# A change to a kernel

A Trainium2 kernel in raw Bass. Each change is traced through the code before it is run; then its result is given, and at the end why.

## The inputs

From the reference program:

~~~python
kernel_name = 'mk_gnn_resnorm_d2_gnn_r16_1a518b'
~~~

The reference program's inputs, by name, type and shape:

~~~text
x: float32 [6250, 128]
src: int32 [106250]
dst: int32 [106250]
edge_attr_32: float32 [106250, 32]
edge_type_2: int32 [106250]
edge_type_8: int32 [106250]
edge_weight: float32 [106250]
L0_gnn_Wq: float32 [128, 128]
L0_gnn_Wk: float32 [128, 128]
L0_gnn_Wv: float32 [128, 128]
L0_gnn_rel_q: float32 [2, 128]
L0_gnn_rel_k: float32 [2, 128]
L0_gnn_rel_v: float32 [2, 128]
L0_gnn_Wt: float32 [32, 128]
L0_gnn_bt: float32 [128]
L0_gnn_Wd1: float32 [2, 64]
L0_gnn_bd1: float32 [64]
L0_gnn_Wd2: float32 [64, 8]
L0_gnn_bd2: float32 [8]
L0_gnn_decay_scale: float32 [8]
L0_gnn_c_mag: float32 []
L0_gnn_hyp_beta: float32 [8]
L0_gnn_logit_alpha: float32 [8]
L0_gnn_Wo: float32 [128, 128]
L0_gnn_bo: float32 [128]
L0_gnn_g1: float32 [128]
L0_gnn_be1: float32 [128]
L0_gnn_g2: float32 [128]
L0_gnn_be2: float32 [128]
L0_gnn_Wf1: float32 [128, 512]
L0_gnn_bf1: float32 [512]
L0_gnn_Wf2: float32 [512, 128]
L0_gnn_bf2: float32 [128]
L1_gnn_task_embedding: float32 [128]
L1_gnn_W_src: float32 [128, 128]
L1_gnn_b_src: float32 [128]
L1_gnn_W_dst: float32 [128, 128]
L1_gnn_b_dst: float32 [128]
L1_gnn_edge_emb: float32 [8, 128]
L1_gnn_att: float32 [4, 32]
L1_gnn_W_out: float32 [128, 128]
L1_gnn_b_out: float32 [128]
L1_gnn_norm_w: float32 [128]
L1_gnn_norm_b: float32 [128]
L1_gnn_W_film: float32 [128, 256]
L1_gnn_b_film: float32 [256]
~~~

## The kernel

This version passes the check below. Parts that the changes do not touch are left out, as marked.

~~~python
import math
from contextlib import ExitStack
import numpy as np
import concourse.bass as bass
from concourse import mybir
F32 = mybir.dt.float32
BF16 = mybir.dt.bfloat16
I32 = mybir.dt.int32
ALU = mybir.AluOpType
ACT = mybir.ActivationFunctionType
AX = mybir.AxisListType
ET = mybir.EngineType
P = 128
# ... lines 14 to 26 left out
RQ = 16
# ... lines 28 to 35 left out
    def __init__(self, sem, per, credit=0):
        self.sem, self.per, self.credit = sem, per, credit
# ... lines 38 to 40 left out
    def __init__(self, eng, sem, base=0):
        self.eng, self.sem, self.base, self.n = eng, sem, base, 0
# ... lines 43 to 50 left out
def apart(eng, passed):
# ... lines 52 to 57 left out
class Sizes:
    def __init__(self, n_nodes, n_tiles):
        self.n = n_nodes
        self.tiles = n_tiles
# ... lines 62 to 67 left out
        self.etiles = self.steps // (P // 2)
        self.joins = math.ceil((self.etiles + self.nb - 1) / JB) * JB
# ... lines 70 to 84 left out
            nodes1(nc, k, w1)
class Kept:
    def __init__(self, nc, ctx, io, sz):
        self.io, self.sz = io, sz
        S, nbp = sz.steps, sz.nbp
        def sb(name, shape, dt=F32):
            return ctx.enter_context(nc.sbuf_tensor(name, shape, dt))
        self.tile_block = sb("tile_block", [2, S], I32)
        self.iden = sb("iden", [P, P])
        self.iota = sb("iota_f", [P, P])
        self.part = sb("part", [P, 1])
        self.wd1 = sb("wd1", [RB + 5, 2 * HID])
# ... lines 97 to 103 stand in the diff
        self.big = sb("big", [P, max(3 * nbp * W1, nbp * (256 + W0))])
        self.qm = self.big[:, 0:nbp * 256].rearrange("p (b c) -> p b c", c=256)
        self.acc0 = self.big[0:BN, nbp * 256:nbp * (256 + W0)].rearrange("p (b c) -> p b c", c=W0)
        a1 = self.big[:, 0:3 * nbp * W1].rearrange("p (u b c) -> p u b c", u=3, c=W1)
        self.acc1 = [a1[0:BN, 1 + u, :, :] for u in range(2)]
        self.xd1 = a1[:, 0, :, :]
        self.pair = sb("pair", [P, RQ0 * QS * R0])
        self.tops = sb("tops", [P, S // (LQ0 * QS), 2])
        self.retired = []
        self.gathered0 = [ctx.enter_context(nc.semaphore(f"gathered0{u}")) for u in range(RQ0)]
        self.gathered = [ctx.enter_context(nc.semaphore(f"gathered{u}")) for u in range(RQ)]
        self.meta_in = ctx.enter_context(nc.semaphore("meta_in"))
        self.decays_in = [ctx.enter_context(nc.semaphore(f"decays_in{u}")) for u in range(2)]
        self.passed = ctx.enter_context(nc.semaphore("passed"))
        def dr(name, shape, dt=F32):
            return nc.dram_tensor(name, shape, dt, kind="Internal").ap()
        self.d_sched = dr("d_sched", (2, S), I32)
        self.d_typerows = dr("d_typerows", (NT, 256))
        self.d_table0 = dr("d_table0", (nbp * BN * 2, 3 * D))
        self.d_index1 = dr("d_index1", (P, S), I32)
# ... lines 124 to 133 left out
        self.d_ent = dr("d_ent", (3, S, 2))
        self.d_joins = dr("d_joins", (2, sz.joins), I32)
        self.d_joinf = dr("d_joinf", (sz.joins,))
# ... lines 137 to 152 left out
def stage(nc, ctx, prefix, retired=None):
    def sb(name, shape, dt=F32):
        return ctx.enter_context(nc.sbuf_tensor(f"{prefix}_{name}", shape, dt))
    def pb(name, shape, dt=F32):
        return ctx.enter_context(nc.psum_tensor(f"{prefix}_{name}", shape, dt))
    def sem(name):
        s = ctx.enter_context(nc.semaphore(f"{prefix}_{name}"))
        if retired is not None:
            retired.append(s.num)
        return s
# ... lines 163 to 178 left out
def prepare(nc, k, ctx):
    io, sz = k.io, k.sz
    T, S, NB = sz.tiles, sz.steps, sz.nb
    C = S // P if S % P == 0 else S // P + 1
    sb, pb, sem = stage(nc, ctx, "pre", k.retired)
    cut = Carve(k.big)
    ends_i = cut([P, 2, T], I32)
    ends = cut([P, 2, T])
    q_i = cut([P, 2, T], I32)
# ... lines 188 to 196 left out
    stepno_i = sb("stepno_i", [P, C], I32)
# ... lines 198 to 201 left out
    both_i = sb("both_i", [P, 2, C], I32)
    io_i = sb("io_i", [P, P], I32)
    types = cut([P, T], I32)
# ... lines 205 to 219 left out
    def on_sync(sp):
# ... lines 221 to 224 left out
        load(la[:, :], io["L0_gnn_logit_alpha"].partition_broadcast(P))
        load(beta[:, :], io["L0_gnn_hyp_beta"].partition_broadcast(P))
# ... lines 227 to 232 left out
        load(ends_i[:, 0, :], io["first"].partition_broadcast(P))
        load(ends_i[:, 1, :], io["last"].partition_broadcast(P))
# ... lines 235 to 241 left out
    def schedule_out(sp):
# ... lines 243 to 245 left out
        for src, dst in ((both_i[:, 0, :], k.d_sched[0]), (both_i[:, 1, :], k.d_sched[1])):
            if full:
                sp.dma_start(dst[0:full * P].rearrange("(c p) -> p c", p=P), src[:, 0:full],
                             allow_slow_non_contiguous=True).then_inc(sched, 16)
                n += 16
            if rest:
                sp.dma_start(dst[full * P:S].rearrange("(p c) -> p c", c=1), src[0:rest, full:full + 1],
                             allow_slow_non_contiguous=True).then_inc(sched, 16)
# ... lines 254 to 259 left out
    def on_gpsimd(pl, more):
# ... lines 261 to 269 left out
        nc.gpsimd.partition_all_reduce(tall[:, :], tmax[:, :], P, bass.bass_isa.ReduceOp.max).then_inc(pool, 1)
# ... lines 271 to 273 left out
    def on_vector(dve):
        v = Chain(dve, vec)
        V = nc.vector
# ... lines 277 to 302 left out
        v(V.tensor_tensor(qf, qf, ff, ALU.subtract))
        v(V.tensor_tensor(count[:, :], q[:, 1, :], q[:, 0, :], ALU.subtract))
        v(V.tensor_scalar(count[:, :], count[:, :], 1.0, None, ALU.add))
        v(V.tensor_tensor_scan(begin[:, :], count[:, :], zero[:, :], 0.0, ALU.add, ALU.add))
        v(V.tensor_tensor(begin[:, :], begin[:, :], count[:, :], ALU.subtract))
        v(V.tensor_tensor(gap[:, :], q[:, 0, :], begin[:, :], ALU.subtract))
        v(V.tensor_copy(dgap[:, 0:1], gap[:, 0:1]))
        v(V.tensor_tensor(dgap[:, 1:T], gap[:, 1:T], gap[:, 0:T - 1], ALU.subtract))
# ... lines 311 to 316 left out
        v(V.tensor_scalar(tno[:, :], tno[:, :], 1.0, 0.0, ALU.subtract, ALU.max))
# ... lines 318 to 325 left out
        v(V.tensor_scalar(sig[:, 1, :], sig[:, 2, :], 1.0, None, ALU.subtract))
# ... lines 327 to 333 left out
    return dict(sync=on_sync, types_out=types_out, schedule_out=schedule_out, gpsimd=on_gpsimd, scalar=on_scalar, vector=on_vector,
                both_i=both_i, bno=bno[:, :], scheduled=vdone, typet_out=typet_out)
def edge_rows(nc, k, ctx, both_i, bno, scheduled, banks):
    io, sz = k.io, k.sz
    S = sz.steps
    C = S // P
    NX = sz.joins
    sb, pb, sem = stage(nc, ctx, "er", k.retired)
    cut = Carve(k.big)
    meta = cut([P, C, 5 * P], I32)
# ... lines 344 to 356 left out
    index1 = sb("index1", [P, S], I32)
    srcf = cut([P, C, P])
    ent = sb("ent", [P, 3, C, 2])
    same = sb("same", [P, C])
    blocks_i = cut([P, S], I32)
    ends = sb("ends", [P, 2, sz.etiles])
    count, begin, gap, dgap, zero, junk = (sb(m, [P, sz.etiles]) for m in ("count", "begin", "gap", "dgap", "zero", "junk"))
    no_i = sb("no_i", [P, 1], I32)
    no, tno, gsum, bno2 = (sb(m, [P, 1]) for m in ("no", "tno", "gsum", "bno2"))
    both2 = sb("both2", [P, 2], I32)
    p_c = [banks[u][:, :].rearrange("p (a b) -> p a b", b=P) for u in range(2)]
    p_s = [banks[2 + u][:, :].rearrange("p (a b) -> p a b", b=P) for u in range(2)]
    p_b = p_c
# ... lines 370 to 375 stand in the diff
            nc.gpsimd.indirect_dma_start(
                meta[:, c, :], None, io["meta"],
                bass.IndirectOffsetOnAxis(ap=both_i[:, 0, c:c + 1], axis=0)).then_inc(k.meta_in, 16)
        nc.gpsimd.iota(no_i[:, :], pattern=[[0, 1]], base=0, channel_multiplier=1).then_inc(numbered, 1)
        pl.wait_ge(k.meta_in, 16 * C)
    def on_vector(dve):
        V = nc.vector
        v = Chain(dve, vec)
        def per_step(a):
            return bc(a, 2, P)
        v.did(V.memset(gate[:, :, :], -BIG))
        dve.wait_ge(k.meta_in, 16 * C)
        v(V.tensor_copy(dstf[:, :, :], meta[:, :, P:2 * P]))
        v.did(V.tensor_copy(srcf[:, :, :], meta[:, :, 0:P]))
        v(V.tensor_tensor(dl[:, :, :], dstf[:, :, :], per_step(bno), ALU.subtract))
# ... lines 391 to 402 left out
        v.did(V.tensor_tensor(is_f[:, :, :], dstf[:, :, :], per_step(dstf[:, :, 0]), ALU.is_equal))
        v.did(V.tensor_tensor(is_l[:, :, :], dstf[:, :, :], per_step(dstf[:, :, P - 1]), ALU.is_equal))
# ... lines 405 to 414 left out
        v(V.tensor_scalar(code[:, :, :], code[:, :, :], 1.0, None, ALU.subtract))
# ... lines 416 to 420 left out
        v(V.tensor_scalar(ent[:, 1, :, :], valid[:, :, both_ends], 1.0, BIG, ALU.subtract, ALU.mult))
        v(V.tensor_scalar(ent[:, 2, :, :], dstf[:, :, both_ends], 1.0, None, ALU.add))
        v(V.tensor_tensor(ent[:, 2, :, :], ent[:, 2, :, :], valid[:, :, both_ends], ALU.mult))
        v(V.tensor_scalar(ent[:, 2, :, :], ent[:, 2, :, :], 1.0, None, ALU.subtract))
# ... lines 425 to 432 left out
        v(V.tensor_tensor(count[:, :], ends[:, 1, :], ends[:, 0, :], ALU.subtract))
        v(V.tensor_scalar(count[:, :], count[:, :], 1.0, None, ALU.add))
        v(V.tensor_tensor_scan(begin[:, :], count[:, :], zero[:, :], 0.0, ALU.add, ALU.add))
        v(V.tensor_tensor(begin[:, :], begin[:, :], count[:, :], ALU.subtract))
        v(V.tensor_tensor(gap[:, :], ends[:, 0, :], begin[:, :], ALU.subtract))
        v(V.tensor_copy(dgap[:, 0:1], gap[:, 0:1]))
        v(V.tensor_tensor(dgap[:, 1:], gap[:, 1:], gap[:, 0:sz.etiles - 1], ALU.subtract))
# ... lines 440 to 443 left out
        v(V.tensor_scalar(tno[:, :], tno[:, :], 1.0, 0.0, ALU.subtract, ALU.max))
        v(V.tensor_scalar(both2[:, 0:1], tno[:, :], float(sz.etiles - 1), None, ALU.min))
# ... lines 446 to 448 left out
        v(V.tensor_copy(k.part[:, :], no[:, :]))
        for j, (dst, ps) in enumerate(((k.code, p_c), (index1, p_s), (k.index0, p_b))):
            for u in range(2):
                n = min(4, C - 4 * u)
                dve.wait_ge(turned, 2 * j + u + 1)
                V.tensor_copy(dst[:, u * 4 * P:u * 4 * P + n * P],
                              ps[u][:, 0:n, :].rearrange("p a b -> p (a b)")).then_inc(edge_major, 1)
    def on_tensor(pe):
        pe.wait_ge(kept, 1)
        for src, ps in ((code, p_c), (srcf, p_s), (both_f, p_b)):
            for u in range(2):
                if src is both_f:
                    pe.wait_ge(edge_major, u + 1)
                for c in range(4 * u, min(4 * u + 4, C)):
                    last = nc.tensor.transpose(ps[u][:, c - 4 * u, :], src[:, c, :], k.iden[:, :])
                last.then_inc(turned, 1)
    def on_sync(sp):
        sp.dma_start(blocks_i[:, :], k.d_sched[1].partition_broadcast(P)).then_inc(ends_in, 16)
# ... lines 467 to 472 left out
        sp.dma_start(by_step(k.d_gate), gate[:, :, :]).then_inc(out, 16)
        sp.wait_ge(rows_done, 2)
        for a in range(3):
            sp.dma_start(by_step(k.d_ent[a]), ent[:, a, :, :], allow_slow_non_contiguous=True).then_inc(ent_out, 16)
        sp.wait_ge(sched2, 1)
        for a in range(2):
            sp.dma_start(k.d_joins[a].rearrange("(p c) -> p c", c=1), both2[0:NX, a:a + 1],
                         allow_slow_non_contiguous=True).then_inc(sched2_out, 16)
        sp.dma_start(k.d_joinf.rearrange("(p c) -> p c", c=1), bno2[0:NX, :],
                     allow_slow_non_contiguous=True).then_inc(sched2_out, 16)
        sp.wait_ge(sched2_out, 48)
# ... lines 484 to 496 stand in the diff
    NGR = sz.tile_groups
    C = sz.steps // P
    PER = 2
    FROM = NGR - NBP // PER
    XT, FT = 6, 4
    sb, pb, sem = stage(nc, ctx, "tab", k.retired)
    qm = k.qm
    cut = Carve(k.pair)
    xall = cut([BN, NBP, D])
    NX = NBP // 3
    by_step = [part_cut([P, H0 * P]) for part_cut in (Carve(k.pair, NBP * D), Carve(k.pair, NBP * D + H0 * P))]
    xsq = cut([BN, NX, D])
    w2 = cut([P, 8, P])
    xt = [cut([P, BN]) for u in range(XT)]
    wqkv = sb("wqkv", [P, 3, D])
    bias = sb("bias", [BN, 2, 2, D])
    btr = sb("btr", [BN, D])
    wd2 = sb("wd2", [P, H0])
    bdv = sb("bdv", [P, 1])
    dsv = sb("dsv", [P, 1])
    feat = [cut([RB + 5, QS * P]) for u in range(FT)]
    hid = [[cut([P, QS * P]) for a in range(2)] for u in range(2)]
    th = [sb(f"th{u}", [P, P]) for u in range(2)]
    decay = [cut([P, P]) for u in range(FT)]
    kmv = [sb(f"kmv{u}", [BN, 2, 3, D]) for u in range(2)]
    pq = [pb(f"pq{u}", [P, 512]) for u in range(2)]
# ... lines 523 to 528 stand in the diff
    vec, toact, fract, prepared, spread_w = (sem(m) for m in ("vec", "toact", "fract", "prepared", "spread_w"))
    feat_in = [sem(f"feat_in{u}") for u in range(FT)]
    x_in = [sem(f"x_in{u}") for u in range(XT)]
    hidden, relu, raw, done, tanh = (sem(m) for m in ("hidden", "relu", "raw", "done", "tanh"))
    decay_out = [sem(f"decay_out{u}") for u in range(FT)]
    step_out = [sem(f"step_out{u}") for u in range(2)]
    projected, q_kept, row_made, scaled_w = sem("projected"), sem("q_kept"), sem("row_made"), sem("scaled_w")
    row_out = [sem(f"row_out{u}") for u in range(2)]
    def blocks(j):
        return range((j - FROM) * PER, (j - FROM) * PER + PER) if j >= FROM else ()
    def early(sp):
        for a in range(2):
            sp.dma_start(wd2[a * HID:(a + 1) * HID, :], io["L0_gnn_Wd2"]).then_inc(mlp_in, 16)
        for to, w in ((bdv, "bd2"), (dsv, "decay_scale")):
            sp.dma_start(to[:, :], io["L0_gnn_" + w].partition_broadcast(TG), allow_slow_non_contiguous=True).then_inc(mlp_in, 16)
    def weights(sp):
        sp.dma_start(xall, io["x"].rearrange("(b p) d -> p b d", p=BN)).then_inc(x_all_in, 16)
        sp.dma_start(cc["c"][:, :], io["c_mag"].partition_broadcast(P)).then_inc(x_all_in, 16)
        for a, w in enumerate(("Wq", "Wk", "Wv")):
            sp.dma_start(wqkv[:, a, :], io["L0_gnn_" + w]).then_inc(weights_in, 16)
        for a, w in enumerate(("rel_k", "rel_v")):
            sp.dma_start(bias[:, :, a, :], io["L0_gnn_" + w].partition_broadcast(BN)).then_inc(weights_in, 16)
        sp.dma_start(btr[:, :], io["L0_gnn_bt"].partition_broadcast(BN)).then_inc(weights_in, 16)
    def on_sync(sp):
# ... lines 553 to 582 left out
    def on_gpsimd(pl):
        pl.wait_ge(toact, 1)
        for c in range(C):
# ... lines 586 to 590 left out
            apart(pl, k.passed)
            nc.gpsimd.indirect_dma_start(
                by_step[c % 2], None, k.d_tile_decay[0:last * TG, :],
                bass.IndirectOffsetOnAxis(ap=k.step_tile[:, c:c + 1], axis=0)).then_inc(k.decays_in[c % 2], 16)
    def first_vector(dve):
        V = nc.vector
# ... lines 597 to 607 left out
    def norms(dve, v):
        V = nc.vector
        dve.wait_ge(x_all_in, 32)
        for b in range(0, NBP, NX):
            v(V.tensor_tensor(xsq, xall[:, b:b + NX, :], xall[:, b:b + NX, :], ALU.mult))
            v(V.tensor_reduce(n["n2"][:, b:b + NX], xsq, AX.X, ALU.add))
# ... lines 614 to 635 left out
    def scales(dve, v):
        V = nc.vector
        dve.wait_ge(fract, 2)
        v(V.tensor_tensor(n["th_n"][:, :], n["th_n"][:, :], n["rz"][:, :], ALU.mult))
        v(V.tensor_tensor(n["cs"][:, :], n["cs"][:, :], n["zt"][:, :], ALU.mult))
        v(V.reciprocal(n["cs"][:, :], n["cs"][:, :]))
        v(V.tensor_tensor(n["sn"][:, :], n["sn"][:, :], n["cs"][:, :], ALU.mult))
        v(V.tensor_scalar(n["sn"][:, :], n["sn"][:, :], cc["npos"][0:BN, :], None, ALU.mult))
        v(V.scalar_tensor_tensor(n["f"][:, :], n["th_n"][:, :], cc["pos"][0:BN, :], n["sn"][:, :], ALU.mult, ALU.add))
        v(V.tensor_tensor(n["nm"][:, :], n["f"][:, :], n["nrm"][:, :], ALU.mult))
        v(V.tensor_scalar(n["ov"][:, :], n["nm"][:, :], cc["mx"][0:BN, :], None, ALU.is_gt))
        v(V.reciprocal(n["sc"][:, :], n["nm"][:, :]))
        v(V.tensor_scalar(n["sc"][:, :], n["sc"][:, :], cc["mx"][0:BN, :], 1.0, ALU.mult, ALU.subtract))
        v(V.tensor_tensor(n["sc"][:, :], n["sc"][:, :], n["ov"][:, :], ALU.mult))
# ... lines 650 to 660 stand in the diff
            V.tensor_scalar(kmv[u][:, :, 1, :], xall[:, b:b + 1, :].broadcast_to([BN, 2, D]), n["s"][:, b:b + 1], None, ALU.mult)
            dve.wait_ge(projected, b + 1)
            kv = pkv[u][0:BN, 0:2 * D].rearrange("p (a d) -> p a d", a=2)
            for y in range(2):
                last = V.tensor_tensor(kmv[u][:, y, 0:3:2, :], kv, bias[:, y, :, :], ALU.add)
            last.then_inc(row_made, 1)
    def on_scalar(act, typet_out, emptied):
        A = nc.scalar
        def load(j):
            u = j % FT
            if j >= FT:
                act.wait_ge(hidden, j - FT + 1)
            m = min(TG, T - j * TG)
            for a in range(2):
                t0 = j * TG + a * (TG // 2)
                if m == TG:
                    act.dma_start(feat[u][a:a + RB + 1:RB, :].bitcast(I32), io["meta"][t0:t0 + TG // 2, 4 * P:5 * P]).then_inc(feat_in[u], 16)
                    act.dma_start(feat[u][2 + a:3 + a + RB:RB, :], k.d_typet[t0:t0 + TG // 2, :]).then_inc(feat_in[u], 16)
                    continue
                for p in range(2):
                    w = min(QS, m - a * (TG // 2) - p * QS)
                    if w > 0:
                        o, t = p * RB, t0 + p * QS
                        act.dma_start(feat[u][o + a:o + a + 1, 0:w * P].bitcast(I32), io["meta"][t:t + w, 4 * P:5 * P]).then_inc(feat_in[u], 16)
# ... lines 685 to 700 left out
        for j in range(NGR):
# ... lines 702 to 705 left out
            for b in blocks(j):
                if b == 0:
                    act.wait_ge(emptied, 1)
# ... lines 709 to 715 left out
            A.activation(th[j % 2][:, :], p_d[j % 2][:, 0:P], ACT.Tanh, bias=bdv[:, :]).then_inc(tanh, 1)
            act.wait_ge(tanh, j + 1)
            if j >= FT:
                act.wait_ge(decay_out[j % FT], 16 * (j // FT))
            A.activation(decay[j % FT], th[j % 2][:, :], ACT.Exp, scale=dsv[:, :]).then_inc(done, 1)
            if j == 11:
                act.wait_ge(toact, 1)
                A.activation(n["nrm"][:, :], n["n2"][:, :], ACT.Sqrt)
                A.activation(cc["sq"][:, :], cc["ac"][:, :], ACT.Sqrt).then_inc(fract, 1)
            if j == 12:
                act.wait_ge(toact, 2)
                A.activation(n["th_n"][:, :], n["z"][:, :], ACT.Tanh)
# ... lines 728 to 734 stand in the diff
            parts = 4 if (j + 1) * TG <= T else 2 * sum(T - j * TG > t for t in range(0, TG, QS))
            pe.wait_ge(feat_in[u], 64 * (j // FT) + 16 * parts)
            if j >= 1:
                pe.wait_ge(relu, 2 * j)
            for p in range(2):
                last = M(p_h[p][:, :], k.wd1[p * RB:p * RB + 5, :], feat[u][p * RB:p * RB + 5, :], start=True, stop=True, tile_position=(p * RB, 0))
            last.then_inc(hidden, 1)
        pe.wait_ge(spread_w, 1)
        hidden_layer(0)
        for j in range(NGR):
            if j == FROM - 3:
                edges(pe)
            if j + 1 < NGR:
                hidden_layer(j + 1)
            for b in blocks(j):
                u = b % 2
# ... lines 751 to 756 stand in the diff
                pe.wait_ge(x_in[b % XT], 16 * (b // XT + 1))
                M(pq[u][0:BN, 0:D], xt[b % XT], wqkv[:, 0, :], start=True, stop=True)
                M(pkv[u][0:BN, 0:2 * D], xt[b % XT], wqkv[:, 1:3, :].rearrange("p a d -> p (a d)"),
                  start=True, stop=True).then_inc(projected, 1)
            pe.wait_ge(relu, 2 * j + 2)
            if j >= 2:
                pe.wait_ge(tanh, j - 1)
            for t in range(8):
                p, q = t // QS, t % QS
                last = M(p_d[j % 2][:, 0:P], w2[:, t, :], hid[j % 2][p][:, q * P:(q + 1) * P], start=(t == 0), stop=(t == 7))
            last.then_inc(raw, 1)
    return dict(early=early, weights=weights, sync=on_sync, first_gpsimd=first_gpsimd, gpsimd=on_gpsimd, first_vector=first_vector, norms=norms, scales=scales,
                rows=rows, scalar=on_scalar, tensor=on_tensor, banks=[*pq, *pkv])
def front(nc, k):
    with ExitStack() as ctx:
        pre = prepare(nc, k, ctx)
        k.step_tile = pre["both_i"][:, 0, :]
        tab = tables0(nc, k, ctx)
        er = edge_rows(nc, k, ctx, pre["both_i"], pre["bno"], pre["scheduled"], tab["banks"])
        with nc.Block() as block:
            @block.sync
            def _(sp):
                pre["sync"](sp)
                tab["early"](sp)
                pre["types_out"](sp)
                tab["weights"](sp)
                pre["schedule_out"](sp)
                er["sync"](sp)
                tab["sync"](sp)
            @block.gpsimd
            def _(pl):
                pre["gpsimd"](pl, tab["first_gpsimd"])
                er["gpsimd"](pl)
                tab["gpsimd"](pl)
            @block.vector
            def _(dve):
                v = tab["first_vector"](dve)
                pre["vector"](dve)
# ... lines 795 to 808 stand in the diff
        n = min(n, k.sz.steps - s0)
    _, vals = nc.values_load_multi_w_load_instructions(
        k.tile_block[which:which + 1, bass.ds(s0, n)], engines=(eng,), min_val=0,
        max_val=(k.sz.nb if which else k.sz.tiles) - 1, skip_runtime_bounds_check_because="clamped where it is worked out")
    return vals
def nth0(i, c, per=1, plus=0):
    v = c * per + plus
    return v if i is None else i * (RQ0 * per) + v
def edges0(nc, k):
    io, sz = k.io, k.sz
    NBP, S, T = sz.nbp, sz.steps, sz.tiles
    W = W0
# ... lines 821 to 827 left out
    with ExitStack() as ctx:
        sb, pb, sem = stage(nc, ctx, "e0", k.retired)
        qm, acc = k.qm, k.acc0
        rows = Carve(k.pair)([P, RQ0 * QS, R0])
# ... lines 832 to 835 left out
        idx = [sb(f"idx{u}", [P, GS], I32) for u in range(3)]
# ... lines 837 to 854 left out
        p_e = pb("p_e", [P, 512])
# ... lines 856 to 883 left out
        with nc.Block() as block:
            @block.sync
            def _(sp):
                tiles = {}
                def load_group(i, c):
# ... lines 889 to 892 left out
                    sp.dma_start(gate[u][:, :], k.d_gate[bass.ds(g * GS, GS), :].unsqueeze(0).broadcast_to([H0, GS, P + 1]))\
                        .then_inc(group_in[u], 16)
                    sp.dma_start(decay[u][:, :], k.d_decay[bass.ds(g * GS, GS), :].rearrange("t (h e) -> h t e", h=H0))\
                        .then_inc(group_in[u], 16)
                def load_node(i, c):
# ... lines 898 to 901 left out
                    for d, a, b in ((k.d_node, 0, BN), (k.d_type2, BN, P)):
                        rows_of = d.rearrange("(g s) e -> g (s e)", s=NQN * QS)[bass.ds(g, 1), :]
                        sp.dma_start(node[u][a:b, :], rows_of.broadcast_to([b - a, NQN * QS * P])).then_inc(node_in[u], 16)
                def load_feat(i, c):
                    if c % 4 == 1 or c == 0:
                        tiles["of"] = load_steps(nc, k, ET.SP, 0, nth0(i, c, QS), 4 if c else 1)
                    if i is not None or c >= 6:
                        sp.wait_ge(times, nth0(i, c - 5))
                    for t in range(QS):
                        j = (c - 1) % 4 * QS + t if c else t
                        sp.dma_start(feat[c % 6][t * TE_ROWS:(t + 1) * TE_ROWS, :],
                                     io["edge_attr"][bass.ds(tiles["of"][j], 1), :, :].rearrange("a r e -> (a r) e"))\
# ... lines 914 to 939 left out
            def _(pl):
                def gather(i, c):
# ... lines 942 to 945 left out
                    apart(pl, k.passed)
                    for t in range(QS):
                        nc.gpsimd.indirect_dma_start(
                            rows[:, c % RQ0 * QS + t, 0:3 * D], None, k.d_table0,
                            bass.IndirectOffsetOnAxis(ap=idx[c // LQ0 % 3][:, c % LQ0 * QS + t:c % LQ0 * QS + t + 1], axis=0))\
# ... lines 951 to 957 left out
            def _(dve):
# ... lines 959 to 963 left out
                def transposed_onehot(i, c):
# ... lines 965 to 970 left out
                    V.tensor_scalar(oht[c % 3][:, :], node[u][:, q:q + QS * P], k.part[:, :], None, ALU.is_equal)\
                        .then_inc(oht_built, 1)
                def emit(i, c):
# ... lines 974 to 976 left out
                    key = rows[:, r:r + QS, 0:D]
                    if live(i, a) and (a % 4 == 3 or a == 0):
                        count["blocks"] = load_steps(nc, k, ET.DVE, 1, nth0(i, a, QS), 4 if a % 4 == 3 else 3)
                    def add(t):
# ... lines 981 to 984 left out
                        to = acc[:, bass.ds(count["blocks"][((a - 3) % 4 if a >= 3 else a) * QS + t], 1), :]
# ... lines 986 to 1011 left out
                    if live(i, w):
                        if i is not None or w >= 2:
                            dve.wait_ge(sums, nth0(i, w - 1, 2))
                        V.tensor_tensor(oh[w % 2][:, :, :], bc(k.iota[:, 0:R_LAST + 1], 1, QS),
                                        bc(k.code[:, bass.ds(nth0(i, w, QS), QS)], 2, R_LAST + 1), ALU.is_equal)
# ... lines 1017 to 1025 left out
                    if live(i, w):
# ... lines 1027 to 1029 left out
                        val = rows[:, r:r + QS, 2 * D:3 * D].rearrange("p t (h d) -> p t h d", h=H0)
                        V.tensor_tensor(val, val, bc(rows[:, r:r + QS, 3 * D:R0], 3, D // H0), ALU.mult).then_inc(scaled, 1)
# ... lines 1032 to 1040 left out
                    if maxing:
                        v.settle()
                        mine = top[m1 // LQ0 % 2]
                        if i is not None or m1 >= 2 * LQ0:
                            dve.wait_ge(kept, group(i, m1, 1, -1))
                        v(V.tensor_tensor_scan(mine[:, ::-1], gate[u][:, 1:P + 1][:, ::-1], fwd[:, ::-1], -3 * BIG,
                                               ALU.add, ALU.max))
                        if i is not None or m1 >= LQ0:
                            dve.wait_ge(exps, group(i, m1))
                        V.tensor_tensor(below[:, :], scaled_l[:, :], mine[:, :], ALU.subtract).then_inc(maxed, 1)
                    v.settle()
                    if live(i, a):
                        dve.sem_inc(added, 1)
# ... lines 1054 to 1063 stand in the diff
                    quads(i, HEAD, emit)
                assert count["base"] - first == PER, (count["base"] - first, PER)
                count["base"] = first + PER * NITER
                for c in range(TAIL, NQUAD + LAG0 + 4):
                    emit(None, c)
            @block.scalar
            def _(act):
                A = nc.scalar
                def index(i, c):
                    if i is not None or c >= 3 * LQ0:
                        b = c - 2 * LQ0 - 1
                        act.wait_ge(rows_in[b % RQ0], slot(i, b, RQ0, 16 * QS))
                    A.copy(idx[c // LQ0 % 3][:, :], k.index0[:, bass.ds(nth0(i, c, QS), GS)]).then_inc(idx_in, 1)
                def emit(i, c):
# ... lines 1078 to 1080 left out
                    if c % LQ0 == 3 and live(i, m1):
                        act.wait_ge(back, group(i, m1, 1, 1))
                        r = m1 % RQ0 * QS
                        A.copy(rows[:, r:r + GS, 3 * D:R0], p_e[:, 0:P].rearrange("p (h t) -> p t h", h=H0)).then_inc(spread, 1)
# ... lines 1085 to 1093 left out
                    if live(i, w):
                        act.wait_ge(evicted, nth0(i, w + 1, 2))
                        act.dma_start(k.d_bound0[bass.ds(nth0(i, w, QS), QS), :, :].rearrange("s k w -> k s w"),
# ... lines 1097 to 1108 left out
                    if c % LQ0 == 1 and live(i, c - 1 - LQ0):
# ... lines 1110 to 1114 left out
                        A.copy(k.tops[:, bass.ds(group(i, g), 1), :], top[g // LQ0 % 2][:, 0:P:P - 1].unsqueeze(1)).then_inc(kept, 1)
# ... lines 1116 to 1119 left out
            def _(pe):
                M = nc.tensor.matmul
                held = {}
                pe.wait_ge(weights_in, 16 * QS)
                def edge(i, c):
                    if c % 4 == 1 or c == 0:
                        held["blocks"] = load_steps(nc, k, ET.PE, 1, nth0(i, c, QS), 4 if c else 1)
# ... lines 1127 to 1131 left out
                    M(p_t[:, :, :].rearrange("p t d -> p (t d)"), feat[c % 6][:, :], wbd[:, :, :].rearrange("p t d -> p (t d)"),
                      start=True, stop=True).then_inc(times, 1)
                    pe.wait_ge(oht_built, nth0(i, c + 1))
                    for t in range(QS):
                        last = M(p_q[:, t, :], oht[c % 3][:, t * P:(t + 1) * P], qm[:, bass.ds(of[t], 1), 0:D], start=True, stop=True)
# ... lines 1137 to 1141 left out
                    M(m[:, :, :], k.iden[:, :], rows[:, r:r + QS, D:2 * D], start=True, stop=False)
                    for t in range(QS):
                        last = M(m[:, t, :], oht[c % 3][:, t * P:(t + 1) * P], qm[:, bass.ds(of[t], 1), D:2 * D],
                                 start=False, stop=(t == QS - 1))
                    last.then_inc(points, 1)
                def emit(i, c):
                    w = c - LAG0 - 1
                    if live(i, w):
                        pe.wait_ge(scaled, nth0(i, w + 1))
                        for h in range(2):
                            if i is not None or w >= 1:
                                pe.wait_ge(evicted, nth0(i, w, 2, h - 1))
                            for t in range(2 * h, 2 * h + 2):
                                last = M(p_r[h][0:R_LAST + 1, t - 2 * h, 0:W], oh[w % 2][:, t, :],
                                         rows[:, w % RQ0 * QS + t, 2 * D:R0], start=True, stop=True)
# ... lines 1157 to 1164 left out
                    if c % LQ0 == 2 and live(i, c - 2 - LQ0):
# ... lines 1166 to 1169 left out
                        nc.tensor.transpose(p_e[:, 0:P], ext[:, :], k.iden[:, :]).then_inc(back, 1)
                edge(None, 0)
                whole(pe, emit)
class Weights0:
    def __init__(self, nc, k, ctx):
        self.io, self.k = k.io, k
        NBP = k.sz.nbp
        sb, pb, sem = stage(nc, ctx, "w0")
# ... lines 1178 to 1189 left out
    def load(self, sp):
        io = self.io
        def bring(dst, src):
            sp.dma_start(dst, src, allow_slow_non_contiguous=True).then_inc(self.loaded, 16)
# ... lines 1194 to 1203 left out
        bring(self.bsd[:, 0, 0:D], io["L1_gnn_b_src"].partition_broadcast(BN))
        bring(self.bsd[:, 1, 0:D], io["L1_gnn_b_dst"].partition_broadcast(BN))
        bring(self.emb1[:, 0:D], io["L1_gnn_edge_emb"])
        bring(self.attb[:, :], io["L1_gnn_att"].rearrange("h d -> (h d)").partition_broadcast(P))
def nodes0(nc, k, w):
    io, sz = k.io, k.sz
    NBP = sz.nbp
# ... lines 1211 to 1213 left out
    with ExitStack() as ctx:
        sb, pb, sem = stage(nc, ctx, "n0", k.retired)
# ... lines 1216 to 1260 left out
        with nc.Block() as block:
            @block.sync
            def _(sp):
# ... lines 1264 to 1267 left out
                for t, (b, n) in enumerate(groups):
                    u = t % 2
                    rows = slice(b * BN, (b + n) * BN)
                    sp.wait_ge(x1_made, done(t, "block"))
                    sp.dma_start(k.d_x1[rows, :].rearrange("(b p) d -> p b d", p=BN), x1[u][:, 0:n, :]).then_inc(x1_out[u], 16)
                    sp.wait_ge(rows_made, done(t, "block"))
                    sp.dma_start(k.d_table1[rows, :].rearrange("(b p) d -> p b d", p=BN), srow[u][:, 0:n, :]).then_inc(rows_out[u], 16)
# ... lines 1275 to 1419 left out
            def _(pe):
                M = nc.tensor.matmul
# ... lines 1422 to 1431 left out
                for it in range(NGR + 3):
                    if at(it):
                        turn(it)
                    if it == 0:
                        pe.wait_ge(biased, 1)
                        M(p_v[:, 0:3], cen[:, :], w.cols[:, 0:3], start=True, stop=True)
                        for c in range(NC):
                            last = M(p_v[:, 3 + c:4 + c], w.wf1[:, c * P:(c + 1) * P], w.cols[:, 3:4], start=True, stop=True)
                        last.then_inc(bias_summed, 1)
                    if at(it - 3):
                        t = it - 3
                        pe.wait_ge(squared3, t + 1)
                        for j in range(groups[t][1]):
                            last = M(p_y3[0:BN, 508 + j:509 + j], sq3[:, j * BN:(j + 1) * BN], mean[:, 0:1], start=True, stop=True)
                        last.then_inc(var3, 1)
                    if at(it - 1):
# ... lines 1448 to 1450 left out
                        for c in range(NC):
                            if t * NC + c >= 2:
                                pe.wait_ge(gelled, t * NC + c - 1)
                            M(p_f[c % 2][:, 0:m], wf1g[:, c * P:(c + 1) * P], h[t % 2][:, 0:m], start=True, stop=True).then_inc(fed, 1)
                    if at(it):
# ... lines 1456 to 1459 left out
                        M(p_y1[:, 0:m], cen[:, :], w.xT[:, c0:c0 + m], start=True, stop=False)
                        pe.wait_ge(lifted, it + 1)
                        M(p_y1[:, 0:m], woc[:, :], agt[:, 0:m], start=False, stop=True).then_inc(summed1, 1)
                    if at(it - 3):
# ... lines 1464 to 1469 left out
                        for j in range(n):
# ... lines 1471 to 1473 left out
                            M(p_out(b)[0:BN, 0:2 * W1 + D], z3[:, j * BN:(j + 1) * BN], wall[:, :], start=True, stop=True)\
                                .then_inc(out_summed, 1)
                    if at(it):
# ... lines 1477 to 1482 left out
                        M(p_v[:, 0:m], mean[:, :], sq1[:, 0:m], start=True, stop=True).then_inc(var1, 1)
                    if at(it - 1):
# ... lines 1485 to 1488 left out
                        M(p_y2[:, 0:m], cg1[:, :], h[t % 2][:, 0:m], start=True, stop=False)
                        for c in range(NC):
                            pe.wait_ge(gelled, t * NC + c + 1)
                            last = M(p_y2[:, 0:m], wf2c[:, c, :], gl[:, c, 0:m], start=False, stop=(c == NC - 1))
                        last.then_inc(summed2, 1)
                    if at(it - 2):
# ... lines 1495 to 1500 left out
                        M(p_y3[:, 0:m], cen[:, :], w.xT[:, c0:c0 + m], start=True, stop=False)
                        pe.wait_ge(n_made, t + 1)
                        M(p_y3[:, 0:m], cg2[:, :], n2[:, 0:m], start=False, stop=True).then_inc(summed3, 1)
                    if at(it - 1):
# ... lines 1505 to 1511 left out
                        M(p_v[:, 0:m], mean[:, :], sq2[:, 0:m], start=True, stop=True).then_inc(var2, 1)
# ... lines 1513 to 1515 left out
def edges1(nc, k):
    io, sz = k.io, k.sz
    NBP, S = sz.nbp, sz.steps
    W = W1
# ... lines 1520 to 1523 left out
    with ExitStack() as ctx:
        sb, pb, sem = stage(nc, ctx, "e1", k.retired)
# ... lines 1526 to 1528 left out
        rows = cut([P, RQ * QS, W])
# ... lines 1530 to 1533 left out
        idx = [sb(f"idx{u}", [P, LQ * QS], I32) for u in range(2)]
# ... lines 1535 to 1545 left out
        p_e = pb("p_e", [P, 512])[:, 0:P]
        index1 = cut([P, S], I32)
# ... lines 1548 to 1568 left out
        with nc.Block() as block:
            @block.sync
            def _(sp):
                sp.dma_start(index1[:, :], k.d_index1).then_inc(index_in, 16)
                sp.dma_start(att[:, :], io["L1_gnn_att"].rearrange("h d -> (h d)").partition_broadcast(P)).then_inc(att_in, 16)
                def group_in(i, c):
# ... lines 1575 to 1578 left out
                    sp.dma_start(node[u][0:BN, :], k.d_node.rearrange("(g s) e -> g (s e)", s=LQ * QS)[bass.ds(g, 1), :]
                                 .broadcast_to([BN, LQ * QS * P])).then_inc(node_in[u], 16)
                    sp.dma_start(node[u][BN:P, :], k.d_type8.rearrange("(g s) e -> g (s e)", s=LQ * QS)[bass.ds(g, 1), :]
# ... lines 1582 to 1584 left out
                    sp.dma_start(gate[u][:, :], k.d_gate[bass.ds(g * (LQ * QS), LQ * QS), :].unsqueeze(0)
# ... lines 1586 to 1595 left out
            def _(pl):
                def gather(i, c):
# ... lines 1598 to 1601 left out
                    apart(pl, k.passed)
                    for t in range(QS):
                        r = c % RQ * QS + t
                        nc.gpsimd.indirect_dma_start(
                            rows[:, r, :], None, k.d_table1,
                            bass.IndirectOffsetOnAxis(ap=idx[c // LQ % 2][:, c % LQ * QS + t:c % LQ * QS + t + 1], axis=0))\
# ... lines 1608 to 1614 left out
            def _(dve):
# ... lines 1616 to 1622 left out
                def transposed_onehot(i, c):
# ... lines 1624 to 1629 left out
                    V.tensor_scalar(oht[c % 4][:, :], node[u][:, q:q + QS * P], k.part[:, :], None, ALU.is_equal).then_inc(oht_built, 1)
                counted = {}
                def emit(i, c):
# ... lines 1633 to 1642 left out
                    if live(i, w):
                        if i is not None or w >= 2:
                            dve.wait_ge(sums, nth(i, w - 1, 2))
                        V.tensor_tensor(oh[w % 2][:, :, :], bc(k.iota[:, 0:R_LAST + 1], 1, QS),
                                        bc(k.code[:, bass.ds(nth(i, w, QS), QS)], 2, R_LAST + 1), ALU.is_equal)
# ... lines 1648 to 1651 left out
                    if live(i, w):
# ... lines 1653 to 1655 left out
                        val = rows[:, r, 0:D].rearrange("p t (h d) -> p t h d", h=H1)
                        V.tensor_tensor(val, val, bc(rows[:, r, D:W], 3, D // H1), ALU.mult).then_inc(scaled, 1)
# ... lines 1658 to 1661 left out
                    def add(t):
# ... lines 1663 to 1666 left out
                        to = acc[t % 2][:, bass.ds(counted["blocks"][(a - 1) % 4 * QS + t if a else t], 1), :]
                        v.settle(but=1)
                        v.did(V.tensor_tensor(to, to, bound[a // 4 % 2][0:BN, a % 4 * QS + t, :].unsqueeze(1), ALU.add))
                    if live(i, a) and (a % 4 == 1 or a == 0):
                        counted["blocks"] = load_steps(nc, k, ET.DVE, 1, nth(i, a, QS), 4 if a else 1)
# ... lines 1672 to 1689 left out
                    if maxing:
                        if i is not None or m >= LQ:
                            dve.wait_ge(exps, m // LQ if i is None else i * 2 + m // LQ)
                        V.tensor_tensor(below[:, :], p_l[:, :], top[u][:, :], ALU.subtract).then_inc(maxed, 1)
# ... lines 1694 to 1711 left out
            def _(act):
                A = nc.scalar
                def index(i, c):
# ... lines 1715 to 1718 left out
                    A.copy(idx[u][:, :], index1[:, bass.ds(nth(i, c, QS), LQ * QS)]).then_inc(idx_in, 1)
                def emit(i, c):
# ... lines 1721 to 1723 left out
                    if c % LQ == 1 and live(i, c - 1 - LQ):
# ... lines 1725 to 1727 left out
                        A.copy(rows[:, r0:r0 + LQ * QS, D:W], p_e[:, :].rearrange("p (h t) -> p t h", h=H1)).then_inc(spread, 1)
                    if live(i, w):
# ... lines 1730 to 1737 left out
                        if w % 4 == 3 or not live(i, w + 1):
                            n = w % 4 + 1
                            act.wait_ge(evicted, nth(i, w + 1, 2))
                            act.dma_start(k.d_bound1[bass.ds(nth(i, w - n + 1, QS), n * QS), :, :].rearrange("s k w -> k s w"),
                                          bound[w // 4 % 2][R_FIRST:R_LAST + 1, 0:n * QS, :]).then_inc(bound_out[w // 4 % 2], 16)
                    if c % LQ == 0 and live(i, m):
# ... lines 1744 to 1747 left out
                        A.copy(k.tops[:, bass.ds(m // LQ if i is None else i * 2 + m // LQ, 1), :],
# ... lines 1749 to 1753 left out
            def _(pe):
                M = nc.tensor.matmul
                held = {}
                def edge(i, c):
                    if c % 4 == 1 or c == 0:
                        held["blocks"] = load_steps(nc, k, ET.PE, 1, nth(i, c, QS), 4 if c else 1)
# ... lines 1760 to 1765 left out
                    for h in range(2):
                        M(x[:, 2 * h:2 * h + 2, 0:W], k.iden[:, :], rows[:, r + 2 * h:r + 2 * h + 2, :], start=True, stop=False)
                        for t in range(2 * h, 2 * h + 2):
                            last = M(x[:, t, 0:W], oht[c % 4][:, t * P:(t + 1) * P],
                                     xd[:, bass.ds(held["blocks"][(c - 1) % 4 * QS + t if c else t], 1), :], start=False, stop=(t == 2 * h + 1))
                    last.then_inc(x_summed, 1)
                def emit(i, c):
# ... lines 1773 to 1779 left out
                    if c % LQ == 1 and live(i, c - 1 - LQ):
# ... lines 1781 to 1784 left out
                        nc.tensor.transpose(p_e[:, :], ext[:, :], k.iden[:, :]).then_inc(back, 1)
                    if live(i, w):
                        pe.wait_ge(scaled, nth(i, w + 1))
                        for h in range(2):
                            if i is not None or w >= 1:
                                pe.wait_ge(evicted, nth(i, w, 2, h - 1))
                            for t in range(2 * h, 2 * h + 2):
                                last = M(p_r[h][0:R_LAST + 1, t - 2 * h, 0:W], oh[w % 2][:, t, :],
                                         rows[:, w % RQ * QS + t, :], start=True, stop=True)
# ... lines 1794 to 1796 left out
def load_joins(nc, k, eng, which, j, bound):
    n = min(16, k.sz.joins - j)
    _, vals = nc.values_load_multi_w_load_instructions(
        k.joins[which:which + 1, bass.ds(j, n)], engines=(eng,), min_val=0,
        max_val=bound - 1, skip_runtime_bounds_check_because="clamped where it is worked out")
    return vals
def join_tiles(nc, k, H, W, LS, d_bound, acc, tag, bring=None):
    sz = k.sz
    S, TE, NJ = sz.steps, sz.etiles, sz.joins
# ... lines 1806 to 1808 left out
    with ExitStack() as ctx:
        sb, pb, sem = stage(nc, ctx, f"jt{tag}", k.retired)
# ... lines 1811 to 1829 left out
        with nc.Block() as block:
            @block.sync
            def _(sp):
                for a, to in ((0, ids), (1, pen)):
                    sp.dma_start(to[:, :], k.d_ent[a].rearrange("s k -> (s k)").partition_broadcast(H)).then_inc(ids_in, 16)
# ... lines 1835 to 1838 left out
            def _(pl):
                for j in range(NJ):
                    nc.gpsimd.tensor_scalar(oh(j), k.iota[:, 0:BN], k.apart[:, j:j + 1], 0.0, ALU.add, ALU.is_equal)\
                        .then_inc(built, 1)
            @block.vector
            def _(dve):
# ... lines 1845 to 1858 left out
                V.tensor_tensor(ids[:, :], top[:, :], bwd[:, :], ALU.subtract).then_inc(below, 1)
# ... lines 1860 to 1866 left out
                for j in range(NJ):
                    if j % 16 == 0:
                        blocks = load_joins(nc, k, ET.DVE, 1, j, sz.nb)
                    if j % JB == 0:
                        dve.wait_ge(sums, j // JB + 1)
                    to = acc[j % len(acc)][:, bass.ds(blocks[j % 16], 1), :]
# ... lines 1873 to 1882 left out
            def _(pe):
# ... lines 1884 to 1893 left out
                for j in range(NJ):
                    if j % 16 == 0:
                        tiles = load_joins(nc, k, ET.PE, 0, j, TE)
# ... lines 1897 to 1900 left out
                    last = nc.tensor.matmul(p_r[j // JB % 3][0:BN, j % JB * W:(j % JB + 1) * W], oh(j),
                                            parts[:, bass.ds(tiles[j % 16], 1), :], start=True, stop=True)
                    if j % JB == JB - 1:
                        last.then_inc(sums, 1)
class Weights1:
    def __init__(self, nc, k, ctx):
        self.io, self.k = k.io, k
        NBP = k.sz.nbp
        sb, pb, sem = stage(nc, ctx, "w1")
# ... lines 1910 to 1919 left out
    def load(self, sp):
# ... lines 1921 to 1926 left out
        bring(self.bfilm[:, :], io["L1_gnn_b_film"].partition_broadcast(P))
        bring(self.wout[:, :], io["L1_gnn_W_out"])
        bring(self.bo[:, :], io["L1_gnn_b_out"].partition_broadcast(P))
        bring(self.nw[:, :], io["L1_gnn_norm_w"].partition_broadcast(BN))
        bring(self.nb[:, :], io["L1_gnn_norm_b"].partition_broadcast(BN))
        bring(self.x1, self.k.d_x1.rearrange("(b p) d -> p b d", p=BN))
def nodes1(nc, k, w):
    io, sz = k.io, k.sz
    NBP = sz.nbp
    W = D + H1
# ... lines 1937 to 1942 left out
        sb, pb, sem = stage(nc, ctx, "n1", k.retired)
# ... lines 1944 to 2145 left out
def kernel(**inputs):
# ... lines 2147 to 2151 left out
    n, edges = x.shape[0], src.shape[0]
    tiles = -(-edges // P)
    pad = tiles * P - edges
    sz = Sizes(n, tiles)
# ... lines 2156 to 2160 left out
    attr = padded(_np.asarray(inputs["edge_attr_32"])).reshape(tiles, P, TE_ROWS)
    time = padded(_np.asarray(inputs["edge_weight"])).reshape(tiles, 1, P)
    x_pad = _np.concatenate([x, _np.zeros((sz.nbp * BN - n, D), x.dtype)])
    arrays = {
# ... lines 2165 to 2169 left out
        "meta": _np.stack([padded(src).reshape(tiles, P), dst.reshape(tiles, P), type2.reshape(tiles, P),
                           type8.reshape(tiles, P), time.reshape(tiles, P).view(_np.int32)], axis=1).reshape(tiles, 5 * P),
# ... lines 2172 to 2186 left out
~~~

## The check

Each version is built for the chip and then run in the instruction-level simulator with its race detector on. The run must end, and the outputs must be finite and agree with the reference within bounds. A version can fail by a data race, a semaphore race, a deadlock, NaN or inf, wrong values, a read of memory that it has not written, or a refusal by the build. The simulator fills memory that was never written with NaN and refuses most reads of bytes that still belong to an earlier tile. The race detector takes semaphore waits and drains, with what follows from them, as order. Queue order serves between TensorE's matmuls and transposes, except in the row-tile case below; on another engine it does not order a compute instruction's write after an earlier compute instruction's read, whatever the distance. It also counts as data races, when nothing orders them, two engines on one PSUM bank and 32-partition quadrant, reads included; two matmuls from different row tiles of one tiling mode into one bank and quadrant; and two Pool instructions in which different Q7 cores both read or both write the same 16 partitions, the cores being counted from each operand's start partition. A wait on an engine's compute instruction covers its earlier compute instructions. Most reads of SBUF or PSUM bytes last written under another tensor's name are refused, padding included.

## Change 1, to the kernel above

~~~diff
--- before.py
+++ after.py
@@ -97,7 +97,6 @@
         self.heads = sb("heads", [P, 3, H0])
         self.code = sb("code", [P, S])
         self.index0 = sb("index0", [P, S], I32)
-        self.entry = sb("entry", [P, sz.etiles])
         self.joinf = sb("joinf", [P, sz.joins])
         self.joins = sb("joins", [2, sz.joins], I32)
         self.apart = sb("apart", [P, sz.joins])
@@ -370,6 +369,8 @@
     vec, edge_major, ent_out, rows_done, ends_in, sched2, out, sched2_out, turned, kept, numbered = (sem(m) for m in (
         "vec", "edge_major", "ent_out", "rows_done", "ends_in", "sched2", "out", "sched2_out", "turned", "kept", "numbered"))
     emptied = sem("emptied")
+    tile_of = sb("tile_of", [sz.etiles, NX], I32)
+    tile_ends = sb("tile_ends", [sz.etiles, P])
     def on_gpsimd(pl):
         pl.wait_ge(scheduled, 1)
         for c in range(C):
@@ -484,13 +485,14 @@
         sp.dma_start(k.joins[:, :], k.d_joins[:, :]).then_inc(out, 16)
         sp.dma_start(k.joinf[:, :], k.d_joinf.partition_broadcast(P)).then_inc(out, 16)
         sp.wait_ge(ent_out, 16 * 3)
-        sp.dma_start(k.entry[:, :], k.d_ent[2].rearrange("(t s) k -> (s k) t", s=P // 2),
-                     allow_slow_non_contiguous=True).then_inc(out, 16)
+        sp.dma_start(tile_of[:, :], k.d_joins[0].partition_broadcast(sz.etiles)).then_inc(out, 16)
+        sp.dma_start(tile_ends[:, :], k.d_ent[2].rearrange("(t s) k -> t (s k)", s=P // 2)).then_inc(out, 16)
         sp.wait_ge(edge_major, 6)
         sp.dma_start(k.d_index1, index1[:, :]).then_inc(out, 16)
-        sp.wait_ge(out, 16 * 8)
+        sp.wait_ge(out, 16 * 9)
         sp.sem_inc(emptied, 1)
-    return dict(sync=on_sync, gpsimd=on_gpsimd, vector=on_vector, tensor=on_tensor, emptied=emptied, edge_major=edge_major)
+    return dict(sync=on_sync, gpsimd=on_gpsimd, vector=on_vector, tensor=on_tensor, emptied=emptied, edge_major=edge_major,
+                tile_of=tile_of, tile_ends=tile_ends)
 def tables0(nc, k, ctx):
     io, sz = k.io, k.sz
     NBP, T = sz.nbp, sz.tiles
@@ -523,6 +525,10 @@
     pkv = [pb(f"pkv{u}", [P, 512]) for u in range(2)]
     p_h = [pb(f"p_h{a}", [P, 512]) for a in range(2)]
     p_d = [pb(f"p_d{u}", [P, 512]) for u in range(2)]
+    p_e = p_d[0][:, 256:256 + sz.joins]
+    tile_f = sb("tile_f", [sz.etiles, sz.joins])
+    pick = sb("pick", [sz.etiles, sz.joins])
+    picked, entered = sem("picked"), sem("entered")
     n = {m: sb(m, [BN, NBP]) for m in ("n2", "nrm", "z", "th_n", "rz", "zt", "zc", "sn", "cs", "f", "nm", "ov", "sc", "s", "sneg")}
     cc = {m: sb(m, [P, 1]) for m in ("c", "cn", "ca", "pos", "npos", "ac", "sq", "rsq", "mx")}
     mlp_in, x_all_in, weights_in, type_rows_in = (sem(m) for m in ("mlp_in", "x_all_in", "weights_in", "type_rows_in"))
@@ -650,11 +656,16 @@
         v(V.tensor_scalar(n["sc"][:, :], n["sc"][:, :], 1.0, None, ALU.add))
         v(V.tensor_tensor(n["s"][:, :], n["f"][:, :], n["sc"][:, :], ALU.mult))
         v(V.tensor_scalar(n["sneg"][:, :], n["s"][:, :], -1.0, None, ALU.mult))
-    def rows(dve, emptied):
+    def rows(dve, v, emptied, tile_of):
         V = nc.vector
         dve.wait_ge(emptied, 1)
+        v(V.tensor_copy(tile_f[:, :], tile_of[:, :]))
+        V.tensor_scalar(pick[:, :], tile_f[:, :], k.part[0:sz.etiles, :], None, ALU.is_equal).then_inc(picked, 1)
         for b in range(NBP):
             u = b % 2
+            if b == 4:
+                dve.wait_ge(entered, 1)
+                V.tensor_tensor(k.apart[:, :], k.joinf[:, :], p_e, ALU.subtract)
             V.tensor_scalar(qm[0:BN, b, D:2 * D], xall[:, b, :], n["sneg"][:, b:b + 1], None, ALU.mult)
             if b >= 2:
                 dve.wait_ge(row_out[u], 16 * (b // 2))
@@ -728,7 +739,7 @@
                 A.activation(n["sn"][:, :], n["zt"][:, :], ACT.Sin)
                 A.activation(n["cs"][:, :], n["zc"][:, :], ACT.Sin).then_inc(fract, 1)
         store(NGR - 1)
-    def on_tensor(pe, edges, edge_major):
+    def on_tensor(pe, edges, edge_major, tile_ends):
         M = nc.tensor.matmul
         def hidden_layer(j):
             u = j % FT
@@ -751,6 +762,8 @@
                 if b == 0:
                     pe.wait_ge(edge_major, 6)
                     pe.wait_ge(scaled_w, 1)
+                    pe.wait_ge(picked, 1)
+                    M(p_e, tile_ends[:, :], pick[:, :], start=True, stop=True).then_inc(entered, 1)
                 if b >= 2:
                     pe.wait_ge(q_kept, b - 1)
                     pe.wait_ge(row_made, b - 1)
@@ -795,14 +808,14 @@
                 tab["norms"](dve, v)
                 er["vector"](dve)
                 tab["scales"](dve, v)
-                tab["rows"](dve, er["emptied"])
+                tab["rows"](dve, v, er["emptied"], er["tile_of"])
             @block.scalar
             def _(act):
                 pre["scalar"](act)
                 tab["scalar"](act, pre["typet_out"], er["emptied"])
             @block.tensor
             def _(pe):
-                tab["tensor"](pe, er["tensor"], er["edge_major"])
+                tab["tensor"](pe, er["tensor"], er["edge_major"], er["tile_ends"])
 def load_steps(nc, k, eng, which, s0, quads):
     n = quads * QS
     if type(s0) is int:
@@ -1054,10 +1067,6 @@
                     count["base"] += v.n
                 for c in range(2):
                     transposed_onehot(None, c)
-                for j in range(k.sz.joins):
-                    if j % 16 == 0:
-                        tiles = load_joins(nc, k, ET.DVE, 0, j, k.sz.etiles)
-                    V.tensor_scalar(k.apart[:, j:j + 1], k.joinf[:, j:j + 1], k.entry[:, bass.ds(tiles[j % 16], 1)], None, ALU.subtract)
                 quads(None, 0, emit)
                 first = count["base"]
                 with dve.Fori(0, NITER) as i:
~~~

### Trace

1. Hunks.
- Kept: `k.entry` is removed.
- edge_rows: new SBUF `tile_of` [etiles, NX] I32 and `tile_ends` [etiles, P].
- edge_rows on_sync: one DMA on `out` becomes two, from `d_joins[0]` and `d_ent[2]`. The wait goes from 16*8 to 16*9, and both tiles are returned.
- tables0: `p_e` is columns 256..256+joins of PSUM `p_d[0]`. New `tile_f`, `pick`, and semaphores `picked`, `entered`.
- rows: copy to `tile_f`, one-hot `pick`, and at b == 4 `k.apart = k.joinf - p_e`.
- on_tensor: new argument, and at b == 0 a wait on `picked` and a matmul into `p_e`.
- front: arguments passed on.
- edges0: the loop that wrote `k.apart` is removed. It held no semaphore waits or increments.

2. The `out` count. One DMA is replaced by two, so 8 becomes 9 and the wait for 144 matches. `d_joins` is read after `sp.wait_ge(sched2_out, 48)` and `d_ent[2]` after `sp.wait_ge(ent_out, 16 * 3)`. `emptied` follows the 144 wait. DVE waits on `emptied` before it reads `tile_of` and `joinf`. PE reads `tile_ends` after `picked`, which follows `emptied`. All of these are ordered.

3. Values. The old `entry[p, t]` has p = (s k), with s in 0..63 and k in 0..1. The new `tile_ends[t, p]` is its transpose. `pick[t, j]` is 1 where `tile_of[t, j] == part[t]`, and `k.part` is copied from `no`, derived from the iota with `channel_multiplier=1`. The matmul gives out[p, j] = sum over t of tile_ends[t, p] * pick[t, j] = entry[p, tile_j]. The tile index is clamped by `ALU.min` to etiles-1. The copy into `k.part` goes through `v(...)` earlier on DVE, and `tile_f` also goes through `v`. The subtraction has one PSUM input, on VectorE, which is legal.

4. Size. Six `edge_major` counts with `n = min(4, C - 4 * u)` give C in 5..8. So S is at most 1024 and etiles at most 16. `both2[0:NX]` needs joins ≤ 128, so `p_e` ends at column 384 or earlier of 512. M = 128, so `p_e` covers all four quadrants of the bank of `p_d[0]`. That is the same bank that the MLP matmuls write and that the Tanh reads.

5. Deadlock? PE at j = FROM waits on `picked`. That needs DVE past `scales` (`fract` 2, from ACT at j == 12) and `emptied` (`edge_major` 6, from DVE's copies after PE `edges` at FROM-3). ACT already waits on `emptied` at b == 0, and PE already waits on `scaled_w`. Where `scaled_w` is raised is left out. DVE at b == 4 waits on `entered`, which PE raises at b == 0, before `projected` 1. DVE has already passed `projected` ≥ 4 by then. If FROM > 12, ACT reaches j == 12 needing from PE only counts that PE issues before j = FROM, and no cycle forms. The value of FROM is not printed.

6. Accumulation bits. The new `start=True` matmul sits in the block loop of j = FROM. That is after the 8-matmul group of j-1 closed and before the group of j opens, and matmuls run in queue order. The later `start=(t == 0)` on `p_d[0]` clears bits, not data (the Trainium skill, "PSUM — Partial Sum Buffer"), so columns 256 and up survive. No group is broken.

7. PE write of `p_e` against the ACT Tanh on `p_d[0]`. The Tanh of step j reads `p_d[j % 2][:, 0:P]` and raises `tanh` to j+1. PE's own guard `pe.wait_ge(tanh, j - 1)` comes after the blocks.
- Does `hidden_layer(FROM + 1)` help? It waits for `relu` ≥ 2(FROM+1), the relus of step FROM. If those are ACT instructions issued in iteration FROM, they follow Tanh FROM-1 and cover it. The producer of `relu` is in left-out lines.
- With FROM even, the last reader of bank `p_d[0]` is Tanh FROM-2. With FROM odd it is Tanh FROM-1.
- This pair stays open on the printed lines.

8. DVE read of `p_e` at b == 4 against the other users of the bank. With PER = 2, blocks 0,1 belong to j = FROM, blocks 2,3 to FROM+1, and blocks 4,5 to FROM+2.
- Before the read, DVE has waited on `entered` 1, and at b = 3 on `projected` ≥ 4. That is the pkv matmul of block 3 in j = FROM+1. It covers PE up to the `p_d` group of j = FROM, but not the group of FROM+1, which is issued after the blocks.
- What orders PE after the read? In block b, PE waits `row_made` ≥ b-1. The read precedes `row_made` 5 (raised at the end of b = 4), and `row_made` 4 was raised before the read. PE waits for 5 only at b = 6, in j = FROM+3.
- So the `p_d` groups of j = FROM+1 and FROM+2 lie between these two points. At b = 4 and b = 5 PE waits for `row_made` 3 and 4 only.
- One of FROM+1 and FROM+2 is even, so one of the two groups writes `p_d[0][:, 0:P]` on all quadrants.

9. Could an indirect chain order those groups? Before a group, PE waits `relu` ≥ 2j+2 and `tanh` ≥ j-1.
- If `relu` comes from ACT, ACT's printed waits on DVE are `toact` and `emptied`, both raised earlier than the read.
- The ACT block code (lines 709 to 715) and the sync code are left out. The name `q_kept` points to a copy that follows `projected`.
- A chain through `decay_out`, or through `x_in` on SP, would have to wait for `row_made` ≥ 5 before j = FROM+2 to order the read first. For FROM odd, the group FROM+1 would have to precede the read. The only further DVE waits are on `row_out`: at b = 3 for 16, the store of row 1, which follows `row_made` 2.
- No printed line orders the read against the group in either direction.

10. The ACT Tanh of that same even step also reads bank `p_d[0]`, with no wait on DVE and none from DVE on `tanh`. The Trainium skill, "PSUM — Partial Sum Buffer", states that two engines on one bank and quadrant collide even at disjoint columns, and even read against read. The check counts this as a data race.

11. Remaining places. `k.apart` is next read by Pool in `join_tiles`, several blocks later. The DVE write has no increment of its own, but the `row_made` increments after it cover it. The added SBUF is at most about 2 KiB per partition, less the removed `entry`. Two semaphores are added, and the total cannot be formed from the printed lines. DVE neighbours of the new instructions touch `qm` and `kmv`, which are other buffers.

12. Weighing. Counts, values and operands are consistent, and no wait cycle appears on the printed lines. The DVE read of `p_e` in bank `p_d[0]` is unordered with a TensorE group and a ScalarE Tanh on that bank for either parity of FROM. The detector judges by ordering, so this is reported on every schedule. The PE write of step 7 may be reported earlier and is of the same class. The forecast is a PSUM bank data race.

Verdict before the run: it fails with a data race (chance of passing: 8 in 100).

### Result

The version failed with a data race.

~~~text
PsumBankConflict: PSUM bank conflict (core 0): PE WRITE(tab_p_d0) and the earlier Activation READ(tab_p_d0) both use PSUM bank 6, partitions 0-31, and nothing orders them: the earlier instruction is Activation instruction #243 and engine PE is only synchronized with Activation instructions through #241.
Prior Instruction I-1537 : ACT Activation wait:S[tab_done]>=23 out=[dt.float32@tab_th0_set:[[128, 128], [1, 128]]] in=[dt.float32@tab_p_d0_set:[[512, 128], [1, 128]], dt.float32@tab_bdv_set:[[1, 128], [1, 1]], 1, 0] func=ActivationFunctionType.Tanh  update:S[tab_tanh]++1
Current Instruction I-2481 :  PE Matmult wait:S[tab_picked]>=1 out=[dt.float32@tab_p_d0_set+256:[[512, 128], [1, 66]]] in=[dt.float32@tab_pick_set:[[66, 14], [1, 66]], dt.float32@er_tile_ends_set:[[128, 14], [1, 128]]] start_tensor_calc=True stop_tensor_calc=True tile_size=(32, 128) tile_position=(0, 0)  update:S[tab_entered]++1
~~~

## Trying a fix

Step 7's open pair: PE's `tab_p_d0` write waits only for `tab_picked`, leaving Activation #243, Tanh, unordered; step 8's read is exposed too. `pkv[0]` has spare columns and printed PE/DVE guards; reading after `projected` 1 and before `row_made` 1 supplies both orders.

~~~diff
--- before.py
+++ after.py
@@ -526,5 +526,5 @@
     p_h = [pb(f"p_h{a}", [P, 512]) for a in range(2)]
     p_d = [pb(f"p_d{u}", [P, 512]) for u in range(2)]
-    p_e = p_d[0][:, 256:256 + sz.joins]
+    p_e = pkv[0][:, 2 * D:2 * D + sz.joins]
     tile_f = sb("tile_f", [sz.etiles, sz.joins])
     pick = sb("pick", [sz.etiles, sz.joins])
@@ -664,7 +664,4 @@
         for b in range(NBP):
             u = b % 2
-            if b == 4:
-                dve.wait_ge(entered, 1)
-                V.tensor_tensor(k.apart[:, :], k.joinf[:, :], p_e, ALU.subtract)
             V.tensor_scalar(qm[0:BN, b, D:2 * D], xall[:, b, :], n["sneg"][:, b:b + 1], None, ALU.mult)
             if b >= 2:
@@ -672,4 +669,7 @@
             V.tensor_scalar(kmv[u][:, :, 1, :], xall[:, b:b + 1, :].broadcast_to([BN, 2, D]), n["s"][:, b:b + 1], None, ALU.mult)
             dve.wait_ge(projected, b + 1)
+            if b == 0:
+                dve.wait_ge(entered, 1)
+                V.tensor_tensor(k.apart[:, :], k.joinf[:, :], p_e, ALU.subtract)
             kv = pkv[u][0:BN, 0:2 * D].rearrange("p (a d) -> p a d", a=2)
             for y in range(2):
~~~

`edge_major` 6 puts the DVE copies out of `pkv[0]` before PE's write. `projected` 1 puts the block 0 matmuls before the DVE read, and `row_made` 1 holds block 2 until after it. Block 0's `start=True` clears bits, not the columns from `2 * D`; the 66 columns fit if D is 128, as the `qm` slices suggest. The left-out ACT lines might read `pkv`, but likely read `pq`, so passing is expected. Chance of passing: 88 in 100.

The patched version passed the check.

The run confirms that both new accesses are ordered in `pkv[0]`; no chip ran it. The left-out ACT lines were a guess. "Waits only for `tab_picked`" is false: PE had also passed `edge_major` 6, `scaled_w` 1 and earlier `tanh` waits. It is a cure: both orders come from waits already there, `pick` and the matmul stay, and the `entered` wait, now implied by `projected` 1, adds none.

## Why change 1 failed

By the check and the Trainium skill, "PSUM — Partial Sum Buffer", two engines on one bank and quadrant need an order. Before the change `pe.wait_ge(tanh, j - 1)` gave it to the `p_d` matmuls. The new matmul stands before that wait in trip FROM and inherits `tanh` ≥ FROM-2, which covers Tanhs through FROM-3. A chip is exposed too (not run): an overlap raises `PSUM_COLLISION` and the reader can get wrong data.

The trace in hindsight. Step 7 named the reported pair but left it open, resting on left-out `relu` lines; it never counted the inherited wait, which misses the bank's last Tanh for either parity. The result settles that `relu` does not cover it. Step 12's "reported on every schedule" is not borne out: the message names the PE write against the Tanh, which that step allowed only as a possible earlier report. The DVE read of steps 8 to 10 is likely a second race (not run alone; step 9 rested partly on left-out lines). The patched version lacks it: the read is in another bank, between `projected` 1 and `row_made` 1. Step 4's bounds hold: 14 `etiles`, 66 joins. Step 5 argued only the case FROM > 12. Step 9 is wrong to list `emptied` among ACT's waits on DVE: `sp.sem_inc(emptied, 1)` raises it on SP.

To carry over. When a new matmul borrows spare columns of a PSUM tile in use, count which semaphore values the PE has already waited for at that exact point, and compare them, with what follows from them, with the last access, read or write, by each other engine to that bank and quadrant. A guard later in the same loop trip covers only the writes after it.
